# A change to a kernel

A Trainium2 kernel in raw Bass for eight cores. Each change is traced through the code before it is run; then its result is given, and at the end why.

## The inputs

From the reference program:

~~~python
kernel_name = 'mk_decoder_preln_d2_seqx_r4_8ad909'
~~~

The reference program's inputs, by name, type and shape, before any split over the cores:

~~~text
x: float32 [16, 128, 256]
ctx_1024: float32 [16, 128, 256]
mask_S2_ff1: float32 [128]
mask_BxS2_bk0: bool [16, 128]
L0_attn_Wq: float32 [256, 256]
L0_attn_Wk: float32 [256, 256]
L0_attn_Wv: float32 [256, 256]
L0_attn_Wo: float32 [256, 256]
L0_attn_bo: float32 [256]
L0_attn_rel_emb: float32 [17]
L0_xattn_Wq: float32 [256, 256]
L0_xattn_bq: float32 [256]
L0_xattn_Wk: float32 [256, 256]
L0_xattn_bk: float32 [256]
L0_xattn_Wv: float32 [256, 256]
L0_xattn_bv: float32 [256]
L0_xattn_Wo: float32 [256, 256]
L0_xattn_bo: float32 [256]
L0_ffn_gate_w: float32 [16, 256]
L0_ffn_w_gate_up: float32 [16, 256, 256]
L0_ffn_w_down: float32 [16, 128, 256]
L0_ffn_shared_w_gate: float32 [704, 256]
L0_ffn_shared_w_up: float32 [704, 256]
L0_ffn_shared_w_down: float32 [256, 704]
L0_ffn_shared_gate_w: float32 [1, 256]
L1_attn_Wq: float32 [256, 256]
L1_attn_Wk: float32 [256, 256]
L1_attn_Wv: float32 [512, 256]
L1_attn_Wg: float32 [512, 256]
L1_attn_Wgk1: float32 [32, 256]
L1_attn_Wgk2: float32 [256, 32]
L1_attn_bgk2: float32 [256]
L1_attn_Wout: float32 [256, 512]
L1_attn_rms_w: float32 [128]
L1_xattn_Wq: float32 [256, 256]
L1_xattn_bq: float32 [256]
L1_xattn_Wk: float32 [256, 256]
L1_xattn_bk: float32 [256]
L1_xattn_Wo: float32 [256, 256]
L1_xattn_bo: float32 [256]
L1_ffn_weight: float32 [256, 256]
L1_ffn_alpha: float32 [1]
L1_ffn_bias: float32 [256]
~~~

## The kernel

This version passes the check below. Parts that the changes do not touch are left out, as marked.

~~~python
from contextlib import ExitStack
import numpy as np
import concourse.bass as bass
from concourse import mybir
F32 = mybir.dt.float32
F32R = mybir.dt.float32r
I32 = mybir.dt.int32
U8 = mybir.dt.uint8
ALU = mybir.AluOpType
ACT = mybir.ActivationFunctionType
AX = mybir.AxisListType.X
NCORES = 8
# ... lines 13 to 18 left out
HD = D // H0
# ... lines 20 to 26 left out
VW = HD + 1
# ... lines 28 to 50 left out
N_CONST = _lay(CONST_AT, (("ident", P), ("quad", HC // 2), ("par", 2), ("means", 2 * P), ("trim", P), ("tri16", NE * NE), ("ones", P)))
# ... lines 52 to 64 left out
x_q_ps x_q km x_s_ps x_sum x_sum_low x_max x_max_low x_shift_low x_exp x_exp_low x_pT_ps x_pT x_o_ps x_inv x_part x_ctx0 x_ctx1 x_cT_ps x_cT x_out_ps
# ... lines 66 to 78 left out
def build(nc, A, out):
    with ExitStack() as ctx:
        def sb(name, shape, dt=F32):
            return ctx.enter_context(nc.sbuf_tensor("on_chip_" + name, shape, dt))
        S = {n: ctx.enter_context(nc.semaphore(n)) for n in SEMS}
        PS = ctx.enter_context(nc.psum_tensor("PS", [P, 8, 512], F32))
        X = sb("X", [P, T, D])
# ... lines 86 to 123 left out
        ident, quad, par, means, trim, ones = (const_of(n) for n in ("ident", "quad", "par", "means", "trim", "ones"))
# ... lines 125 to 138 left out
        va = sb("va", [P, T, H0, VW])
# ... lines 140 to 144 left out
        vx = sb("vx", [P, T, H0, VW])
        vlow = [sb(f"vlow{n}", [P, T, H0 // n, n * VW]) for n in (2, 4)]
        mx = sb("mx", [P, T, H0, 3])
# ... lines 148 to 211 left out
        L_A, L_X, L_E, L_G, L_M, L_F = range(LAYERS)
# ... lines 213 to 242 left out
        def ln_ps(layer, t):
            bank = own(t) if layer == L_X else (6 if layer == L_E else 4) + t
            return PS[:, bank, 0:D]
        def own(t):
            return 4 * t
        S_BANK = (1, 2, 7)
        PT_BANK = (5, 6)
        O_BANK = ((0, 3), (4, 3))
# ... lines 251 to 261 left out
        GQ = 4
        NQ = H0 // GQ
        def scores_of(n, level):
            at = {1: 0, 2: GQ * LV[1], 0: GQ * (LV[1] + LV[2])}[level]
            return sc2[n % 3][:, at:at + GQ * LV[level]].rearrange("p (h k) -> p h k", h=GQ)
        def pairs(t, q):
            n = t * NQ + q
            return 2 * n, 2 * n + 1
        @block.sync
        def _(sp):
# ... lines 272 to 290 left out
            sp.wait_ge(S["x_s_ps"], T * NQ)
# ... lines 292 to 308 left out
        def _(gp):
# ... lines 310 to 324 left out
            gp.affine_select(ident, zeros, [[-1, P]], ALU.not_equal, 1.0, base=0, channel_multiplier=1)\
# ... lines 326 to 330 left out
            gp.memset(va[:, :, :, HD:VW], 1.0).then_inc(S["filled"], 1)
            gp.memset(vx[:, :, :, HD:VW], 0.75).then_inc(S["filled"], 1)
# ... lines 333 to 346 left out
            def x_sum_low(t, q):
                n = t * NQ + q
                pair = scores_of(n, 1).rearrange("p h (k a) -> p h k a", a=2)
                gp.wait_ge(S["x_sum"], n + 1)
                gp.tensor_tensor(scores_of(n, 2), pair[:, :, :, 0], pair[:, :, :, 1], ALU.add)\
# ... lines 352 to 359 left out
            def x_shift_low(t, q):
                n = t * NQ + q
                for lv in (1, 2):
# ... lines 363 to 365 left out
                    gp.tensor_tensor(s, s, over(mx[:, t, GQ * q:GQ * (q + 1), lv], 2, LV[lv]), ALU.subtract)\
# ... lines 367 to 445 left out
        def _(act):
# ... lines 447 to 498 left out
            def x_exp(t, q):
                n = t * NQ + q
                act.wait_ge(S["x_max"], n + 1)
                for i in range(GQ):
                    k = act.activation(scores_of(n, 0)[:, i, :], PS[:, S_BANK[n % 3], i * P:(i + 1) * P], ACT.Exp,
                                       bias=mx[:, t, GQ * q + i, 0:1])
                k.then_inc(S["x_exp"], 1)
            def x_exp_low(t, q):
                n = t * NQ + q
# ... lines 508 to 661 left out
                act.wait_ge(S["g_z_ps"], t + 1)
                for c in range(DC):
                    k = act.activation(g_t1[t][:, c, :], PS[:, 2 + t, c * P:(c + 1) * P], ACT.Abs,
                                       bias=col("l_bgk", c), scale=1.0)
                k.then_inc(S["g_abs"], 1)
            def g_exp(t):
                act.wait_ge(S["g_abs"], t + 1)
                act.activation(g_t1[t], g_t1[t], ACT.Exp, scale=-1.0).then_inc(S["g_exp"], 1)
            def g_ln(t):
                act.wait_ge(S["g_exp"], t + 1)
                act.activation(g_t1[t], g_t1[t], ACT.Ln, bias=1.0).then_inc(S["g_ln"], 1)
            def g_values(t):
                act.wait_ge(S["g_v_ps"], t + 1)
                act.activation(g_v[t], PS[:, 4 + t, :], ACT.Copy).then_inc(S["g_v"], 1)
            def g_eq(t):
                act.wait_ge(S["g_dq"], t + 1)
                act.activation(g_zb[t], g_zb[t], ACT.Exp, scale=1.0 / GATE_NORM).then_inc(S["g_eq"], 1)
            def g_ek(t):
                act.wait_ge(S[f"g_dk{t}"], 1)
                act.activation(g_kx[t], g_kx[t], ACT.Exp, scale=1.0 / GATE_NORM).then_inc(S["g_ek"], 1)
            def g_silu(t):
                act.wait_ge(S["g_g_ps"], t + 1)
                act.activation(g_gate[t], PS[:, t, :], ACT.Silu).then_inc(S["g_gate"], 1)
            def g_squares(t):
                for n in range(2):
                    act.wait_ge(S["g_o_ps"], 2 * t + n + 1)
                    if n:
                        act.wait_ge(S["g_y"], 2 * t + 1)
                    act.activation(g_sq[t][:, 2 * n:2 * n + 2], turned(t, n).rearrange("p (h t) -> p h t", h=2),
                                   ACT.Square).then_inc(S["g_sq"], 1)
            def m_keys():
                act.wait_ge(S["m_kq_ps"], 1)
                act.activation(m_kq.rearrange("p c t k -> p (c t k)"), PS[:, 3, :], ACT.Copy, scale=-1.0)\
                    .then_inc(S["m_kq"], 1)
            def m_exp(t):
                act.wait_ge(S["m_low"], t + 1)
                act.activation(m_e[t], m_s[t], ACT.Exp, bias=m_low[:, t:t + 1], scale=-1.0,
                               accum_out=m_sum[:, t:t + 1]).then_inc(S["m_exp"], 1)
            def m_turned(t):
                act.wait_ge(S["m_pT_ps"], t + 1)
                act.activation(m_pT[t], PS[:, 4 + t, P:2 * P], ACT.Copy).then_inc(S["m_pT"], 1)
            exp_ln_table()
            copy_T(L_G,0)
            copy_T(L_G,1)
            m_keys()
            g_gk1(0)
            g_gk1(1)
            g_abs(0)
            g_exp(0)
            g_ln(0)
            g_qks(0)
            g_abs(1)
            g_exp(1)
            g_ek(0)
            g_ln(1)
            g_eq(0)
            g_eq(1)
            g_qks(1)
            g_ek(1)
            g_values(0)
            g_silu(0)
            g_values(1)
            g_squares(0)
            g_silu(1)
            g_squares(1)
            copy_T(L_M,0)
            exp_ln_table()
            copy_T(L_M,1)
            m_exp(0)
            m_exp(1)
            m_turned(0)
            m_turned(1)
            copy_T(L_F,0)
            copy_T(L_F,1)
        @block.tensor
        def _(pe):
            def product(ps, lhsT, rhs, chunks=DC):
                for c in range(chunks):
                    m = pe.matmul(ps, lhsT(c), rhs(c), start=(c == 0), stop=(c == chunks - 1))
                return m
# ... lines 742 to 747 stand in the diff
                    pe.wait_ge(S["x_pT"], 2 * T * NQ)
                for c in range(DC):
                    m = pe.transpose(ln_ps(layer, t)[:, c * P:(c + 1) * P], xn[:, t, c * P:(c + 1) * P], ident)
                m.then_inc(S["ln_T_ps"], 1)
            def a_q(t):
                pe.wait_ge(S["ln_T"], nth(L_A, t))
                pe.wait_ge(S["ld_aw"], DMA)
                for oc in range(DC):
                    m = product(PS[:, 6 + t, oc * P:(oc + 1) * P],
                                lambda c: a_wq[:, c, oc * P:(oc + 1) * P], lambda c: xnT[:, c, t, :])
                m.then_inc(S["a_q_ps"], 1)
            def a_k(t):
                pe.wait_ge(S["ln_T"], nth(L_A, t))
                pe.wait_ge(S["ld_aw"], DMA)
                for oc in range(DC):
                    m = product(PS[:, 4 + t, oc * P:(oc + 1) * P],
                                lambda c: a_wk[:, c, oc * P:(oc + 1) * P], lambda c: xnT[:, c, t, :])
                m.then_inc(S["a_k_ps"], 1)
            def a_values(t):
                pe.wait_ge(S["a_kh"], t + 1)
                pe.wait_ge(S["ld_aw2"], DMA)
                product(PS[:, 4 + t, D:2 * D], lambda c: xnT[:, c, t, :], lambda c: a_wv[:, c, :])\
                    .then_inc(S["a_v_ps"], 1)
            def a_scores(t):
                pe.wait_ge(S["masks"], 3)
                if t:
                    pe.wait_ge(S["a_v"], 2)
                    pe.wait_ge(S["a_qT"], 2)
                for r in range(PAIRS):
                    pe.matmul(a_bank(t, r), ident_r, hide4.rearrange("p h k -> p (h k)"), start=True, stop=False)
                pe.wait_ge(S["a_qT"], t + 1)
                pe.wait_ge(S["a_kh"], t + 1)
                for c in range(DC):
                    for r in range(PAIRS):
                        m = pe.matmul(a_bank(t, r)[:, c * 2 * P:(c + 1) * 2 * P], a_qT[of_pair(r), t, c, :],
                                      a_km[of_pair(r), t, c].rearrange("p h k -> p (h k)"), start=False,
                                      stop=(c == DC - 1))
                m.then_inc(S["a_s_ps"], 1)
            def a_turn(t, g):
                pe.wait_ge(S["a_exp"], t * 4 + g + 1)
                pe.wait_ge(S["a_top"], t * 4 + (3 if g < 2 else 4))
                for h in range(4 * g, 4 * g + 4):
                    m = pe.transpose(a_bank(t, g)[:, (h % 4) * P:(h % 4 + 1) * P], sc[:, t, h, :], ident)
                m.then_inc(S["a_pT_ps"], 1)
            def a_av(t, g):
                if g == 0:
                    pe.wait_ge(S["a_v"], t + 1)
                    pe.wait_ge(S["filled"], 3)
                pe.wait_ge(S["a_pT"], t * 4 + g + 1)
                for h in range(4 * g, 4 * g + 4):
                    m = pe.matmul(PS[:, own(t), h * VW:(h + 1) * VW], pT[:, g, (h % 4) * P:(h % 4 + 1) * P], va[:, t, h, :],
                                  start=True, stop=True)
                m.then_inc(S["a_o_ps"], 1)
            def a_ctx_T(t):
                pe.wait_ge(S["a_ctx"], t + 1)
                for c in range(DC):
                    m = pe.transpose(PS[:, own(t), c * P:(c + 1) * P], cx[:, t, c * P:(c + 1) * P], ident)
                m.then_inc(S["a_cT_ps"], 1)
            def a_out(t):
                pe.wait_ge(S["a_cT"], t + 1)
                product(PS[:, own(t), D:2 * D], lambda c: cxT[:, t, c, :], lambda c: a_wo[:, c, :])\
                    .then_inc(S["a_out_ps"], 1)
            def keys_of_context(w, bank, done):
                for oc in range(DC):
                    m = product(PS[:, bank, oc * D:(oc + 1) * D], lambda c: w[:, c, oc * P:(oc + 1) * P],
                                lambda c: ctxT[:, c, :, :].rearrange("p t k -> p (t k)"))
                m.then_inc(S[done], 1)
            def x_k():
                pe.wait_ge(S["ld_ctx"], DMA)
                pe.wait_ge(S["ld_xw"], DMA)
                pe.wait_ge(S["a_pT"], 2)
                keys_of_context(x_wk, 1, "x_k_ps")
            def x_v():
                pe.wait_ge(S["ld_ctx"], DMA)
                pe.wait_ge(S["ld_xw"], DMA)
                pe.wait_ge(S["a_pT"], 3)
                for t in range(T):
                    m = product(PS[:, 2, t * D:(t + 1) * D], lambda c: ctxT[:, c, t, :], lambda c: x_wv[:, c, :])
                m.then_inc(S["x_v_ps"], 1)
            def x_v_low():
                pe.wait_ge(S["x_k"], 1)
                pe.wait_ge(S["x_v"], 1)
                pe.wait_ge(S["a_pT"], 4)
                pe.wait_ge(S["ld_const2"], DMA)
                for n in range(2):
                    for t in range(T):
                        m = pe.matmul(PS[:, VL_BANK[n], t * D:(t + 1) * D].rearrange("p (h d) -> p h d", h=H0),
                                      means[:, n * P:(n + 1) * P], vx[:, t, :, 0:HD], start=True, stop=True)
                m.then_inc(S["x_vl_ps"], 1)
            def m_k():
                pe.wait_ge(S["ld_m"], DMA)
                pe.wait_ge(S["x_pT"], 2 * T * NQ - 1)
                keys_of_context(m_wk, 5, "m_k_ps")
            def m_values():
                pe.wait_ge(S["ld_m"], DMA)
                pe.wait_ge(S["x_exp"], T * NQ)
                for t in range(T):
                    m = product(PS[:, 2, t * D:(t + 1) * D], lambda c: ctxT[:, c, t, :], lambda c: m_wo[:, c, :])
                m.then_inc(S["m_v_ps"], 1)
            def x_q(t):
                pe.wait_ge(S["ln_T"], nth(L_X, t))
                for oc in range(DC):
                    m = product(PS[:, own(t), D + oc * P:D + (oc + 1) * P],
                                lambda c: x_wq[:, c, oc * P:(oc + 1) * P], lambda c: xnT[:, c, t, :])
                m.then_inc(S["x_q_ps"], 1)
            def x_scores(t, c):
                n = t * NQ + 2 * c
                pe.wait_ge(S["x_q"], t + 1)
                pe.wait_ge(S["km"], t * DC + c + 1)
# ... lines 857 to 863 stand in the diff
                for half in range(2):
                    lanes = slice(half * P // 2, (half + 1) * P // 2)
                    pe.matmul(PS[:, S_BANK[(n + half) % 3], :], xq[lanes, t, c, :],
                              km[lanes, t, c].rearrange("p h k -> p (h k)"), start=True, stop=True)\
                        .then_inc(S["x_s_ps"], 1)
            def x_turn(t, q, j):
                n = t * NQ + q
                m = pairs(t, q)[j]
                bank = PT_BANK[m % 2]
                pe.wait_ge(S["x_exp"], n + 1)
                pe.wait_ge(S["x_exp_low"], 2 * n + 2)
                if m < 2:
                    pe.wait_ge(S["a_pT"], 4 + bank % 4 + 1)
                else:
                    pe.wait_ge(S["x_pT"], m - 1)
                turns = [scores_of(n, 0)[:, 2 * j, :], scores_of(n, 0)[:, 2 * j + 1, :],
                         scores_of(n, 1)[:, 2 * j:2 * j + 2].rearrange("p h k -> p (h k)"),
                         scores_of(n, 2).rearrange("p h k -> p (h k)")]
                for i, probs in enumerate(turns[0:4 if j == 0 else 3]):
                    k = pe.transpose(PS[:, bank, i * P:(i + 1) * P], probs, ident)
                k.then_inc(S["x_pT_ps"], 1)
            def x_av(t, q, j):
                m = pairs(t, q)[j]
                bank = O_BANK[t][q // 2]
                if q == 0 and j == 0:
                    pe.wait_ge(S["x_v"], 1)
                    pe.wait_ge(S["x_vl"], 1)
                    pe.wait_ge(S["x_q"], t + 1)
                    pe.wait_ge(S["a_pT"], 2 * 4)
                if t and q == 2 and j == 0:
                    pe.wait_ge(S["x_part"], 2)
                pe.wait_ge(S["x_pT"], m + 1)
                h = GQ * q + 2 * j
                first = h % (H0 // 2)
                products = [(0, first, vx[:, t, h, :]), (0, first + 1, vx[:, t, h + 1, :]),
                            (1, first, vlow[0][:, t, h // 2, :]), (2, first, vlow[1][:, t, q, :])]
                for i, (level, head, values) in enumerate(products[0:4 if j == 0 else 3]):
                    o = (level * H0 // 2 + head) * VW
                    k = pe.matmul(PS[:, bank, o:o + VW * max(1, 2 * level)], pT2[:, m % 4, i * P:(i + 1) * P], values,
                                  start=True, stop=True)
                k.then_inc(S["x_o_ps"], 1)
            def x_ctx_T(t):
                pe.wait_ge(S[f"x_ctx{t}"], (4, 2)[t])
                for c in range(DC):
                    m = pe.transpose(PS[:, own(t), c * P:(c + 1) * P], cx[:, t, c * P:(c + 1) * P], ident)
                m.then_inc(S["x_cT_ps"], 1)
            def x_out(t):
                pe.wait_ge(S["x_cT"], t + 1)
                product(PS[:, own(t), D:2 * D], lambda c: cxT[:, t, c, :], lambda c: x_wo[:, c, :])\
                    .then_inc(S["x_out_ps"], 1)
            pe.wait_ge(S["filled"], 1)
            keep_warm(16, 0, xq[:, 0, 0, :])
            pe.wait_ge(S["masks"], 1)
            for t in range(T):
                ln_T(L_A, t)
            keep_warm(4, 0, xq[:, 0, 0, :])
            a_q(0)
            a_k(0)
            a_k(1)
            a_scores(0)
            a_values(0)
            a_values(1)
            a_q(1)
            a_turn(0,0)
            a_scores(1)
            a_av(0,0)
            a_turn(0,1)
            a_turn(0,2)
            a_turn(0,3)
            a_av(0,1)
            a_av(0,2)
            a_av(0,3)
            x_k()
            a_ctx_T(0)
            x_v()
            a_out(0)
            a_turn(1,0)
            a_turn(1,1)
            a_turn(1,2)
            x_v_low()
            ln_T(L_X,0)
            x_q(0)
# ... lines 946 to 961 stand in the diff
            x_av(0,0,1)
            x_scores(1,0)
            x_turn(0,2,0)
            x_av(0,1,0)
            x_turn(0,2,1)
            x_av(0,1,1)
            x_turn(0,3,0)
            x_av(0,2,0)
            x_turn(0,3,1)
            x_scores(1,1)
            x_turn(1,0,0)
            x_av(0,2,1)
            x_turn(1,0,1)
            x_av(0,3,0)
            x_av(0,3,1)
            x_turn(1,1,0)
            x_turn(1,1,1)
            x_av(1,0,0)
            x_av(1,0,1)
            x_turn(1,2,0)
            x_turn(1,2,1)
            x_av(1,1,0)
            x_ctx_T(0)
            x_av(1,1,1)
            x_av(1,2,0)
            x_out(0)
            x_turn(1,3,0)
            x_turn(1,3,1)
            x_av(1,2,1)
            x_av(1,3,0)
            x_av(1,3,1)
            m_k()
            x_ctx_T(1)
            ln_T(L_E,0)
            x_out(1)
            m_values()
            ln_T(L_E,1)
            keep_warm(6)
            def gate_up(b):
                n = rows_of(b)
                pe.wait_ge(S["w_low"], b + 1)
                if b == 0:
                    pe.wait_ge(S["e_xhigh"], T)
                if b >= NU:
                    pe.wait_ge(S["hh"], b - NU + 1)
                elif b == 2:
                    pe.wait_ge(S["m_v"], 1)
                halves = ((wgu_high, x_high), (wgu_low, x_high), (wgu_high, x_low))
                steps = [(w, x, c) for w, x in halves for c in range(DC)]
                for g in range(2) if n > FE // 2 else (slice(0, 2),):
                    for i, (w, x, c) in enumerate(steps):
                        if b == 0 and x is x_low and c == 0:
                            pe.wait_ge(S["e_xlow"], T)
                        ps = PS[0:n, b % NU, g * D:(g + 1) * D] if n > FE // 2 else PS[0:2 * n, b % NU, 0:T * P]
                        m = pe.matmul(ps, half_of(w[b % NW], b)[:, g, c, :], x[:, c, :, :].rearrange("p t k -> p (t k)"),
                                      start=(i == 0), stop=(i == len(steps) - 1))
                m.then_inc(S["gu_ps"], 1)
            def down_sum(b, t):
                e = b - NS
                return PS[:, 6 + t, 0:D] if plain(b) else PS[:, 4 + e % 2, t * D:(t + 1) * D]
            def plain_down(b):
                n = rows_of(b)
                pe.wait_ge(S["hh"], b + 1)
                if b >= NS:
                    pe.wait_ge(S["acc"], 1)
                for t in range(T):
                    m = pe.matmul(down_sum(b, t), hh[0:n, b % NH, t * P:(t + 1) * P], down_of(b),
                                  start=(b == 0 or b >= NS), stop=(b >= NS - 1))
                m.then_inc(S["d_ps"], 1)
            def down(b):
                e = b - NS
                pe.wait_ge(S["dn_low"], e + 1)
                pe.wait_ge(S["hh_low"], e + 1)
                if e >= 2:
                    pe.wait_ge(S["acc"], e)
                halves = ((hh_high, wdn_high), (hh_high, wdn_low), (hh_low, wdn_high))
                for t in range(T):
                    for i, (h, w) in enumerate(halves):
                        m = pe.matmul(down_sum(b, t), h[:, b % NW, t * P:(t + 1) * P], w[:, e % NDN],
                                      start=(i == 0), stop=(i == len(halves) - 1))
                m.then_inc(S["d_ps"], 1)
# ... lines 1043 to 1108 left out
                m.then_inc(S["g_a_ps"], 1)
            def g_attend(t):
                pe.wait_ge(S["g_at"], t + 1)
                pe.wait_ge(S["g_v"], t + 1)
                pe.wait_ge(S["g_min"], t + 1)
                for h in range(H1):
                    m = pe.matmul(turned(t, h // 2)[:, (h % 2) * P:(h % 2 + 1) * P], g_v[t][:, h * P:(h + 1) * P],
                                  g_at[t][:, h % 2, h // 2, :], start=True, stop=True)
                    if h % 2:
                        m.then_inc(S["g_o_ps"], 1)
            def g_sum(t):
                pe.wait_ge(S["g_sq"], 2 * t + 2)
                for h in range(H1):
                    m = pe.matmul(PS[:, 4 + t, 2 * D - H1 + h:2 * D - H1 + h + 1], g_sq[t][:, h, :], ones[:, 0:1], start=True,
                                  stop=True)
                m.then_inc(S["g_ss_ps"], 1)
            def g_out(t, n):
                pe.wait_ge(S["g_wo"], 1)
                pe.wait_ge(S["g_y"], 2 * t + 2 - n)
                if n == 0:
                    pe.wait_ge(S["g_sq"], 2 * t + 2)
                for h in (2 * n, 2 * n + 1):
                    m = pe.matmul(PS[:, (0 if n else 6) + t, (h % 2) * D:(h % 2 + 1) * D],
                                  g_gate[t][:, h * P:(h + 1) * P], l_wo[:, h, :], start=True, stop=True)
                m.then_inc(S["g_out_ps"], 1)
            def m_fold():
                pe.wait_ge(S["m_k"], 1)
                for oc in range(DC):
                    m = product(PS[:, 3, oc * D:(oc + 1) * D], lambda c: m_wq[:, c, oc * P:(oc + 1) * P],
                                lambda c: mkT[:, c].rearrange("p t k -> p (t k)"))
                m.then_inc(S["m_kq_ps"], 1)
            def m_bias():
                pe.wait_ge(S["m_hide"], 2)
                product(PS[:, 2, 0:D], lambda c: m_nbq[:, c, :], lambda c: mkT[:, c].rearrange("p t k -> p (t k)"))\
                    .then_inc(S["m_kb_ps"], 1)
            def m_scores(t):
                pe.wait_ge(S["m_kq"], 1)
                pe.wait_ge(S["ln_T"], nth(L_M, t))
                product(PS[:, 2 + t, 0:P], lambda c: xnT[:, c, t, :], lambda c: m_kq[:, c, t, :])\
                    .then_inc(S["m_s_ps"], 1)
            def m_turn(t):
                pe.wait_ge(S["m_exp"], t + 1)
                pe.transpose(PS[:, 4 + t, P:2 * P], m_e[t], ident).then_inc(S["m_pT_ps"], 1)
            def m_attend(t):
                pe.wait_ge(S["m_v"], 1)
                pe.wait_ge(S["m_pT"], t + 1)
                pe.matmul(PS[:, 6 + t, D:2 * D], m_pT[t], m_v[:, t, :], start=True, stop=True).then_inc(S["m_o_ps"], 1)
            def f_out(t):
                pe.wait_ge(S["w_step"], 5)
                pe.wait_ge(S["ln_T"], nth(L_F, t))
                product(PS[:, 2 + t, 0:D], lambda c: xnT[:, c, t, :], lambda c: f_w[:, c, :]).then_inc(S["f_out_ps"], 1)
            def gap_warm(n):
                pe.wait_ge(S["acc"], NE - 1)
                keep_warm(n, 5)
            m_bias()
            m_fold()
            gap_warm(5)
            ln_T(L_G,0)
            gap_warm(4)
            ln_T(L_G,1)
            g_gk1(0)
            g_qks(0)
            g_z(0)
            g_gk1(1)
            g_qks(1)
            g_z(1)
            g_values(0)
            g_values(1)
            g_gates(0)
            g_gates(1)
            g_scores(0)
            g_scores(1)
            g_attend(0)
            keep_warm(0)
            g_attend(1)
            g_sum(0)
            g_out(0,1)
            g_out(0,0)
            g_sum(1)
            g_out(1,1)
# ... lines 1189 to 1194 stand in the diff
            m_turn(0)
            m_turn(1)
            m_attend(0)
            m_attend(1)
            keep_warm(1)
            keep_warm(2)
            keep_warm(1)
            keep_warm(0)
            ln_T(L_F,0)
            ln_T(L_F,1)
            f_out(0)
            f_out(1)
            keep_warm(2)
        @block.vector
        def _(dv):
            def ln_stats(layer, t):
                i = nth(layer, t) - 1
                if layer:
                    dv.wait_ge(S["x_done"], nth(layer - 1, t))
                dv.bn_stats(ln_st[:, i, :], X[:, t]).then_inc(S["ln_stats"], 1)
                dv.wait_ge(S["ln_stats"], i + 1)
                dv.bn_aggr(ln_mv[:, i, :], ln_st[:, i, :]).then_inc(S["ln_aggr"], 1)
                dv.wait_ge(S["ln_aggr"], i + 1)
                dv.tensor_scalar(ln_var[:, i:i + 1], ln_mv[:, i, 1:2], EPS, None, ALU.add).then_inc(S["ln_var"], 1)
            def ln_apply(layer, t):
                i = nth(layer, t) - 1
                dv.wait_ge(S["ln_rstd"], i + 1)
                dv.tensor_scalar(xn[:, t], X[:, t], ln_mv[:, i, 0:1], ln_rs[:, i:i + 1], ALU.subtract, ALU.mult)\
                    .then_inc(S["ln_xn"], 1)
            def norm(layer):
                for t in range(T):
                    ln_stats(layer, t)
                for t in range(T):
                    ln_apply(layer, t)
            def a_split(t):
                dv.wait_ge(S["ld_const"], 2 * DMA)
                dv.wait_ge(S["a_k_ps"], t + 1)
                dv.tensor_tensor(a_km[:, t], over(two(PS[:, 4 + t, 0:D]), 2, 2), over(over(par, 1, DC), 3, P), ALU.mult)\
                    .then_inc(S["a_kh"], 1)
            def a_lowest(t, g):
                dv.wait_ge(S["a_s_ps"], t + 1)
                dv.wait_ge(S["rel"], 1)
                for h in range(4 * g, 4 * g + 4):
                    k = dv.tensor_tensor_reduce(sc[:, t, h, :], a_score(t, h), nA[:, :], 1.0, -BIG, ALU.mult, ALU.max,
                                                top[:, t, h:h + 1])
                k.then_inc(S["a_top"], 1)
                if not by_pool(t, g):
                    dv.wait_ge(S["a_top"], t * 4 + g + 1)
                    dv.tensor_scalar(low[:, t, 4 * g:4 * g + 4], top[:, t, 4 * g:4 * g + 4], -float(HD) ** -0.5, None,
                                     ALU.mult).then_inc(S["a_low"], 1)
            def a_norm(t):
                dv.wait_ge(S["a_o_ps"], (t + 1) * 4)
                o = PS[:, own(t), 0:H0 * VW].rearrange("p (h d) -> p h d", h=H0)
                dv.reciprocal(o_inv[:, t].unsqueeze(2), o[:, :, HD:VW]).then_inc(S["a_inv"], 1)
                dv.wait_ge(S["a_inv"], t + 1)
                dv.tensor_tensor(cx[:, t].rearrange("p (h d) -> p h d", h=H0), o[:, :, 0:HD],
                                 over(o_inv[:, t], 2, HD), ALU.mult).then_inc(S["a_ctx"], 1)
            def a_add(t):
                dv.wait_ge(S["a_out_ps"], t + 1)
                dv.wait_ge(S["biased"], t + 1)
                dv.tensor_tensor(X[:, t], PS[:, own(t), D:2 * D], X[:, t], ALU.add).then_inc(S["x_done"], 1)
            def x_values():
                dv.wait_ge(S["filled"], 4)
                dv.wait_ge(S["vlow_filled"], 8)
                dv.wait_ge(S["ld_rows"], DMA)
                dv.wait_ge(S["x_v_ps"], 1)
                for t in range(T):
                    k = dv.tensor_tensor(vx[:, t, :, 0:HD], heads(PS[:, 2, t * D:(t + 1) * D]), heads(row("x_bv")),
                                         ALU.add)
                k.then_inc(S["x_v"], 1)
            def heads(ap):
                return ap.rearrange("p (h d) -> p h d", h=H0)
            def x_values_low():
                dv.wait_ge(S["vlow_filled"], 8)
                dv.wait_ge(S["x_vl_ps"], 1)
                for n, v in enumerate(vlow):
                    heads_at_once = 2 * (n + 1)
                    w = P // heads_at_once
                    means_of = PS[:, VL_BANK[n], :].rearrange("p (t g i d) -> p t g i d", t=T, g=H0 // heads_at_once,
                                                         i=heads_at_once)
                    for i in range(heads_at_once):
                        k = dv.tensor_copy(v[i * w:(i + 1) * w, :, :, i * VW:i * VW + HD],
                                           means_of[i * w:(i + 1) * w, :, :, i])
                k.then_inc(S["x_vl"], 1)
            def x_gate():
                dv.wait_ge(S["x_sig"], 2)
                dv.tensor_scalar(col("x_sm"), col("x_sm"), 1.0, None, ALU.add).then_inc(S["x_sigmoid"], 1)
                dv.wait_ge(S["x_sigmoid"], 1)
                dv.reciprocal(col("x_sm"), col("x_sm")).then_inc(S["x_sigmoid"], 1)
# ... lines 1284 to 1301 stand in the diff
                dv.wait_ge(S["x_sum"], n + 1)
                dv.tensor_reduce(best[:, :, 1], scores_of(n, 1), AX, ALU.max).then_inc(S["x_max_low"], 1)
                dv.wait_ge(S["x_sum_low"], n + 1)
                dv.tensor_reduce(best[:, :, 2], scores_of(n, 2), AX, ALU.max).then_inc(S["x_max_low"], 1)
            def x_norm(t, half):
                dv.wait_ge(S["x_o_ps"], 2 * (t * NQ + 2 * half + 2))
                n = 2 * t + half + 1
                o = PS[:, O_BANK[t][half], 0:8 * 3 * VW].rearrange("p (l h d) -> p h l d", h=8, l=3)
                dv.reciprocal(o2_inv[:, half].unsqueeze(3), o[:, :, :, HD:VW]).then_inc(S["x_inv"], 1)
                dv.wait_ge(S["x_inv"], n)
                if t:
                    dv.wait_ge(S["x_ctx0"], 2 * half + 2)
                dv.tensor_tensor(o2_part[:, half], o[:, :, :, 0:HD], over(o2_inv[:, half], 3, HD), ALU.mult)\
                    .then_inc(S["x_part"], 1)
                if t == 0:
                    return
                dv.wait_ge(S["x_part"], n)
                dv.tensor_reduce(cx[:, t, half * P:(half + 1) * P].rearrange("p (h d) -> p h d", h=8),
                                 o2_part[:, half].rearrange("p h l d -> p h d l"), AX, ALU.add)\
                    .then_inc(S["x_ctx1"], 1)
            def x_add(t):
                dv.wait_ge(S["x_out_ps"], t + 1)
                dv.wait_ge(S["biased"], T + t + 1)
                dv.scalar_tensor_tensor(out=X[:, t], in0=PS[:, own(t), D:2 * D], scalar=col("x_sm"), in1=X[:, t],
                                        op0=ALU.mult, op1=ALU.add).then_inc(S["x_done"], 1)
            for v in vlow:
                dv.memset(v[:, :, :, :], 0.0).then_inc(S["vlow_filled"], 1)
            dv.wait_ge(S["vlow_filled"], 2)
            for n, v in zip((2, 4), vlow):
                for i in range(n):
                    rows_at = slice(i * P // n, (i + 1) * P // n)
                    dv.memset(v[rows_at, :, :, i * VW + HD:(i + 1) * VW], 3.0).then_inc(S["vlow_filled"], 1)
            dv.wait_ge(S["ld_x"], DMA)
            norm(L_A)
            def e_x_low(t):
                dv.wait_ge(S["e_xhigh"], t + 1)
                dv.tensor_tensor(x_low[:, :, t, :], two(ln_ps(L_E, t)), x_high.bitcast(F32)[:, :, t, :], ALU.subtract)\
                    .then_inc(S["e_xlow"], 1)
            a_split(0)
            a_split(1)
            a_lowest(0,0)
            a_lowest(0,1)
            a_lowest(0,2)
            a_lowest(0,3)
            a_lowest(1,0)
            a_lowest(1,1)
            a_lowest(1,2)
            a_lowest(1,3)
            a_norm(0)
            x_values()
            a_add(0)
            ln_stats(L_X,0)
# ... lines 1354 to 1387 stand in the diff
            x_add(0)
            ln_stats(L_E,0)
            x_norm(1,1)
            ln_apply(L_E,0)
            x_add(1)
            ln_stats(L_E,1)
            e_x_low(0)
            ln_apply(L_E,1)
            e_x_low(1)
            def route():
                dv.wait_ge(S["logits"], 1)
                dv.tensor_reduce(l1[:, :], lg[:, :, 0:NE], AX, ALU.max).then_inc(S["top1"], 1)
                dv.wait_ge(S["top1"], 1)
                dv.tensor_tensor(lg_exp[:, :, :], lg[:, :, 0:NE], over(l1[:, :], 2, NE), ALU.subtract)\
                    .then_inc(S["shift_l"], 1)
                yield
                for t in range(T):
                    li, lj = over(lg[:, t, 0:NE], 2, NE), over(lg[:, t, 0:NE], 1, NE)
                    dv.tensor_tensor(cmp[:, t], lj, li, ALU.is_gt)
                    dv.tensor_tensor(cmq[:, t], lj, li, ALU.is_equal).then_inc(S["ranked"], 1)
                    yield
                dv.wait_ge(S["ranked"], T)
                for t in range(T):
                    k = dv.tensor_tensor(cmq[:, t], cmq[:, t], tri16, ALU.mult)
                k.then_inc(S["ranked"], 1)
                yield
                dv.wait_ge(S["ranked"], T + 1)
                dv.tensor_tensor(cmp.rearrange("p a b c -> p (a b c)"), cmp.rearrange("p a b c -> p (a b c)"),
                                 cmq.rearrange("p a b c -> p (a b c)"), ALU.add).then_inc(S["ranked"], 1)
                yield
                dv.wait_ge(S["ranked"], T + 2)
                dv.tensor_reduce(rank[:, :, :], cmp, AX, ALU.add).then_inc(S["ranked"], 1)
                yield
                dv.wait_ge(S["ranked"], T + 3)
                dv.wait_ge(S["exp_l"], 1)
                dv.scalar_tensor_tensor(out=comb[:, :, 0:NE], in0=rank[:, :, :], scalar=2.0, in1=lg_exp[:, :, :],
                                        op0=ALU.is_lt, op1=ALU.mult).then_inc(S["selected"], 1)
                dv.wait_ge(S["expg"], 1)
                dv.tensor_scalar(comb[:, :, NE:NE + 1], comb[:, :, NE:NE + 1], 1.0, None, ALU.add)\
                    .then_inc(S["selected"], 1)
                dv.wait_ge(S["selected"], 1)
                dv.tensor_reduce(wsum[:, :], comb[:, :, 0:NE], AX, ALU.add).then_inc(S["selected"], 1)
                dv.wait_ge(S["selected"], 2)
                dv.reciprocal(comb[:, :, NE:NE + 1], comb[:, :, NE:NE + 1]).then_inc(S["comb"], 1)
                yield
                dv.wait_ge(S["selected"], 3)
                dv.reciprocal(wsum[:, :], wsum[:, :]).then_inc(S["selected"], 1)
                dv.wait_ge(S["selected"], 4)
                dv.tensor_tensor(comb[:, :, 0:NE], comb[:, :, 0:NE], over(wsum[:, :], 2, NE), ALU.mult)\
                    .then_inc(S["comb"], 1)
                yield
            def ternary_step():
                dv.wait_ge(S["ld_m"], DMA)
                dv.tensor_reduce(f_stat[:, 0:1], f_w.rearrange("p c n -> p (c n)"), AX, ALU.add,
                                 apply_absolute_value=True).then_inc(S["w_tot"], 1)
            def ternary_limits():
                dv.wait_ge(S["w_mean"], 1)
                dv.tensor_scalar(f_stat[:, 1:2], PS[:, 5, 0:1], 1.0 / (D * D), 0.7, ALU.mult, ALU.mult)\
                    .then_inc(S["w_step"], 1)
                dv.wait_ge(S["w_step"], 1)
                dv.tensor_scalar(f_stat[:, 2:3], f_stat[:, 1:2], -1.0, None, ALU.mult).then_inc(S["w_step"], 1)
            def ternary():
                fw, flt = f_w.rearrange("p c n -> p (c n)"), x_wq.rearrange("p c n -> p (c n)")
                dv.wait_ge(S["w_step"], 2)
                dv.tensor_scalar(flt, fw, f_stat[:, 2:3], None, ALU.is_lt).then_inc(S["w_step"], 1)
                dv.wait_ge(S["w_step"], 3)
                dv.scalar_tensor_tensor(out=fw, in0=fw, scalar=f_stat[:, 1:2], in1=flt, op0=ALU.is_gt,
                                        op1=ALU.subtract).then_inc(S["w_step"], 1)
                dv.wait_ge(S["w_step"], 4)
                dv.tensor_scalar(fw, fw, col("f_alpha"), None, ALU.mult).then_inc(S["w_step"], 1)
            def prepare():
                dv.wait_ge(S["ld_gla"], 6 * DMA)
                dv.tensor_scalar(l_wo[:, :, :], l_wo[:, :, :], col("l_rms"), None, ALU.mult).then_inc(S["g_wo"], 1)
                yield
                dv.tensor_scalar(m_hide.rearrange("p t k -> p (t k)"), pad4[:, :].bitcast(U8), BIG, None, ALU.mult)\
                    .then_inc(S["m_hide"], 1)
                for c in range(DC):
                    k = dv.tensor_scalar(m_nbq[:, c, :], ones, col("m_bq", c), -1.0, ALU.mult, ALU.mult)
                k.then_inc(S["m_hide"], 1)
                yield
# ... lines 1468 to 1665 left out
def constants():
    p, k = np.arange(P)[:, None], np.arange(P)[None, :]
    e = np.arange(NE)
    pieces = {
        "ident": p == k,
# ... lines 1671 to 1723 left out
    for core in range(NCORES):
# ... lines 1725 to 1739 left out
~~~

## The check

Each version is built for the chip and then run in the instruction-level simulator with its race detector on. The run must end, and the outputs must be finite and agree with the reference within bounds. A version can fail by a data race, a semaphore race, a deadlock, NaN or inf, wrong values, a read of memory that it has not written, or a refusal by the build. The simulator fills memory that was never written with NaN and refuses most reads of bytes that still belong to an earlier tile.

## Change 1, to the kernel above

~~~diff
--- before.py
+++ after.py
@@ -742,6 +742,8 @@
             def keep_warm(n, bank=0, operand=ident):
                 for _ in range(n):
                     pe.matmul(PS[:, bank, 0:P], operand, operand, start=True, stop=True)
+            def fill(bank):
+                pe.matmul(PS[:, bank, 8 * 3 * VW:8 * 3 * VW + 96], ident, ident[:, 0:96], start=True, stop=True)
             def ln_T(layer, t):
                 pe.wait_ge(S["ln_xn"], nth(layer, t))
                 if layer == L_E:
@@ -857,7 +859,6 @@
                 if n == 0:
                     pe.wait_ge(S["x_vl"], 1)
                 else:
-                    pe.wait_ge(S["x_sum"], n - 1)
                     pe.wait_ge(S["x_exp"], n - 1)
                 if n == 2:
                     pe.wait_ge(S["a_pT"], 4 + 4)
@@ -946,16 +947,24 @@
             a_av(1,0)
             a_turn(1,3)
             x_scores(0,0)
+            fill(3)
             a_av(1,1)
             a_av(1,2)
+            fill(3)
             a_av(1,3)
+            fill(3)
             a_ctx_T(1)
+            fill(3)
             a_out(1)
+            fill(3)
             x_turn(0,0,0)
+            fill(3)
             x_scores(0,1)
+            fill(3)
             x_turn(0,0,1)
             ln_T(L_X,1)
             x_turn(0,1,0)
+            fill(3)
             x_av(0,0,0)
             x_q(1)
             x_turn(0,1,1)
@@ -1189,6 +1198,7 @@
             g_out(1,0)
             keep_warm(14,2)
             ln_T(L_M,0)
+            keep_warm(3,2)
             ln_T(L_M,1)
             m_scores(0)
             m_scores(1)
@@ -1284,18 +1294,15 @@
                 dv.wait_ge(S["x_sigmoid"], 2)
                 dv.tensor_scalar(row("x_bo"), row("x_bo"), 2.0, col("x_sm"), ALU.mult, ALU.mult)\
                     .then_inc(S["x_bias"], 1)
-            def x_pair(t, q):
+            def x_max(t, q):
                 n = t * NQ + q
                 dv.wait_ge(S["x_s_ps"], n + 1)
                 if n >= 3:
                     dv.wait_ge(S["x_pT_ps"], 2 * (n - 2))
-                pair = PS[:, S_BANK[n % 3], :].rearrange("p (h k a) -> p h k a", h=GQ, a=2)
+                s = PS[:, S_BANK[n % 3], :].rearrange("p (h k) -> p h k", h=GQ)
+                pair = s.rearrange("p h (k a) -> p h k a", a=2)
                 dv.tensor_reduce(scores_of(n, 1), pair, AX, ALU.add).then_inc(S["x_sum"], 1)
-            def x_max(t, q):
-                n = t * NQ + q
-                dv.wait_ge(S["x_s_ps"], n + 1)
-                dv.tensor_reduce(mx[:, t, GQ * q:GQ * (q + 1), 0], PS[:, S_BANK[n % 3], :].rearrange("p (h k) -> p h k", h=GQ),
-                                 AX, ALU.max, negate=True).then_inc(S["x_max"], 1)
+                dv.tensor_reduce(mx[:, t, GQ * q:GQ * (q + 1), 0], s, AX, ALU.max, negate=True).then_inc(S["x_max"], 1)
             def x_max_low(t, q):
                 n = t * NQ + q
                 best = mx[:, t, GQ * q:GQ * (q + 1)]
@@ -1354,34 +1361,26 @@
             x_gate()
             ln_apply(L_X,0)
             x_values_low()
-            x_pair(0,0)
             x_max(0,0)
             x_max_low(0,0)
             a_norm(1)
-            x_pair(0,1)
             x_max(0,1)
             x_max_low(0,1)
             a_add(1)
             ln_stats(L_X,1)
             ln_apply(L_X,1)
-            x_pair(0,2)
             x_max(0,2)
             x_max_low(0,2)
-            x_pair(0,3)
             x_max(0,3)
             x_max_low(0,3)
-            x_pair(1,0)
             x_max(1,0)
             x_max_low(1,0)
-            x_pair(1,1)
             x_max(1,1)
             x_max_low(1,1)
-            x_pair(1,2)
             x_max(1,2)
             x_max_low(1,2)
             x_norm(0,0)
             x_norm(0,1)
-            x_pair(1,3)
             x_max(1,3)
             x_max_low(1,3)
             x_norm(1,0)
~~~

### Trace

1. The diff, hunk by hunk.
   - PE, `fill(bank)`: a new matmul with no semaphore, writing `PS[:, bank, 8*3*VW : 8*3*VW+96]` from `ident`.
   - PE, `x_scores`: drops `pe.wait_ge(S["x_sum"], n - 1)` and keeps `x_exp >= n - 1`.
   - PE schedule: eight `fill(3)` calls between `x_scores(0,0)` and `x_av(0,0,0)`.
   - PE schedule: `keep_warm(3,2)` between `ln_T(L_M,0)` and `ln_T(L_M,1)`, writing bank 2, columns 0:128.
   - DVE: `x_pair` is merged into `x_max`; semaphores `x_sum` and `x_max`, banks `S_BANK`, buffers `sc2` and `mx`.
   - DVE schedule: the eight `x_pair` calls disappear.

2. Shapes. `a_turn` takes g = 0..3 with four heads each, so H0 = 16. The xnT products run over DC chunks of P, and `PS[:, 2, t*D:(t+1)*D]` for two tiles fills a 512-column bank, so D = 256, HD = 16, VW = 17. Then 8\*3\*17 = 408 and `fill` writes columns 408..503. In bytes that is 1632 to 2016, inside the 2048 of one bank. The operands are 128x128 and 128x96 in fp32 from SBUF, the output is fp32 PSUM on 128 partitions. `keep_warm` uses the same `ident` on both sides, and `ident` has been used by `ln_T` and `a_turn` already. The instruction is legal.

3. Does `fill(3)` hit bank 3 while another engine reads it? The Trainium skill, on PSUM, says two engines in one bank and quadrant collide even at disjoint columns, so columns 408+ give no protection alone. The earlier users of bank 3 must be found. `a_bank` is left out, but the waits show its pattern: `x_k` writes bank 1 after `a_pT >= 2`, `x_v` bank 2 after 3, and `PT_BANK` 5 and 6 wait for 6 and 7. So group (0,3) holds bank 3, released at `a_pT >= 4`. `x_v_low`, earlier on PE, has `pe.wait_ge(S["a_pT"], 4)`. That copy is finished before any fill, and the exps and `a_lowest` reads that preceded `a_turn(0,3)` are finished too through `a_exp` and `a_top`.

4. `VL_BANK` is also left out and may include bank 3. Its readers are the copies in `x_values_low`, whose last one increments `x_vl`. The first `fill(3)` comes after `x_scores(0,0)`, where n = 0 takes the branch `pe.wait_ge(S["x_vl"], 1)`. VectorE is strict FIFO, with the increment on the last copy, so all six copies have read by then. This holds whichever banks `VL_BANK` names.

5. During the fills, who else uses bank 3? In PE order from the first fill: `a_av(1,1..3)`, `a_ctx_T(1)` and `a_out(1)` write bank 4; `x_turn(0,0,0)` bank 5, `x_scores(0,1)` banks 7 and 1, `x_turn(0,0,1)` bank 6, `ln_T(L_X,1)` bank 4, `x_turn(0,1,0)` bank 5. None produces data in bank 3, so no ACT or DVE reader of it is pending. The next producer is `x_av(0,2,0)` with `O_BANK[0][1]` = 3, well after the last fill. Its reader `x_norm(0,1)` waits for `x_o_ps >= 16`, reached only by later matmuls. The TensorE page says MATMULs start and complete in program order, so the fills have landed before those increments.

6. Can a fill damage values or accumulate bits in bank 3? `x_av` writes at most (16+4)\*17+68 = 408 columns, and `x_norm` reads `0:8*3*VW`. Every product in `x_av` is a single matmul with `start=True`, and no group is open across a fill call, since calls stand between whole functions. The zero region cleared by a fill costs nothing.

7. The dropped `x_sum` wait. The bank of score group n is read by three instructions: the sum, the max, the exps. `x_scores(t,c)` overwrites the banks of groups n-3 and n-2.
   - n = 2 (first): banks 7 and 1; bank 1 held group 0; the wait is `x_exp >= 1`.
   - n = 4 (middle): n%3 = 1 and 2, so banks 2 and 7, old groups 1 and 2; the wait is `x_exp >= 3`, groups 0..2.
   - n = 6 (last): banks 1 and 2, old groups 3 and 4; the wait is `x_exp >= 5`, groups 0..4.

   Does `x_exp` also cover the sum? `x_exp` has `act.wait_ge(S["x_max"], n + 1)`, and the max is issued right after the sum on VectorE. In the FIFO of that engine the sum has finished when the max increments. The chain sum, max, exp, PE is therefore complete. It is the same chain that already protected the max's own read, for which PE never had a direct wait.

8. The merged `x_max`. Lost with the separate function is only the second, identical `x_s_ps >= n + 1`. The wait `x_pT_ps >= 2*(n-2)` for n >= 3 stays before the sum: for n = 3 it needs 2, both turns of group 0, the previous user of `sc2[0]`; for n = 7 it needs 10, through group 4, which owned `sc2[1]`. In the old schedule each `x_pair(t,q)` stood directly before `x_max(t,q)`, at (0,0), (0,1) and on to (1,3). The DVE instruction stream is therefore unchanged. The view `s` is `p h k` with k = 128, and `pair` splits it into 64 by 2, matching `scores_of(n, 1)`. All eight calls of the removed name are gone in the shown schedule.

9. Counters. `x_sum` still gets one increment per group and `x_sum_low` and `x_max_low` wait for n + 1. `x_max` likewise. `x_s_ps` totals 8, which `sp.wait_ge(S["x_s_ps"], T * NQ)` needs. No semaphore gained an incrementer.

10. Deadlock? `fill` and `keep_warm` neither wait nor increment, one wait was removed, and no order among the waiting instructions changed. No new cycle can arise.

11. `keep_warm(3,2)`. `keep_warm(14,2)` already writes the same columns of bank 2 just earlier on PE. Between the two stands only `ln_T(L_M,0)`, in bank 4 by `ln_ps`, so no fresh reader of bank 2 can exist. The next writer is `m_scores(0)` into `PS[:, 2, 0:P]`, starting its group with `start` at c = 0, as `product` shows, and its readers need `m_s_ps`. Program order on PE keeps the warm writes before it.

12. Weighing. The riskiest new access is the first `fill(3)` against VectorE's reads of the low-level means, closed by `pe.wait_ge(S["x_vl"], 1)` in `x_scores(0,0)`. The removed `x_sum` wait is implied by `x_exp` through `x_max`. No fault was found; what remains open is a bank 3 reader in left-out code. The forecast is a pass.

Verdict before the run: it passes the check (chance of passing: 94 in 100).

### Result

The version passed the check.

## Why change 1 passed

A near version failed with a data race:

~~~text
PsumBankConflict: PSUM bank conflict (core 0): DVE READ(PS) and the earlier PE WRITE(PS) both use PSUM bank 4, partitions 0-31, and nothing orders them: the earlier instruction is PE instruction #159 and engine DVE is only synchronized with PE instructions through #158.
Prior Instruction I-1077 :  PE Matmult out=[dt.float32@PS_set+2456:[[4096, 128], [1, 96]]] in=[dt.float32@on_chip_const_set:[[902, 128], [1, 96]], dt.float32@on_chip_const_set:[[902, 128], [1, 128]]] start_tensor_calc=True stop_tensor_calc=True tile_size=(128, 128) tile_position=(0, 0) 
[cut]
~~~

From that version to this one:

~~~diff
--- before.py
+++ after.py
@@ -948,23 +948,23 @@
             a_turn(1,3)
             x_scores(0,0)
+            fill(3)
             a_av(1,1)
-            fill(4)
             a_av(1,2)
-            fill(4)
+            fill(3)
             a_av(1,3)
-            fill(4)
+            fill(3)
             a_ctx_T(1)
+            fill(3)
             a_out(1)
-            fill(4)
+            fill(3)
             x_turn(0,0,0)
-            fill(4)
+            fill(3)
             x_scores(0,1)
-            fill(4)
+            fill(3)
             x_turn(0,0,1)
             ln_T(L_X,1)
             x_turn(0,1,0)
-            fill(4)
+            fill(3)
             x_av(0,0,0)
-            fill(4)
             x_q(1)
             x_turn(0,1,1)
~~~

The risk is a `fill`: a PE write with no semaphore. A reader that waits for an increment issued before the fill is not ordered with it, unless PE has waited for that reader's completion before the fill.

The near version shows this. Its PE write starts at `PS_set+2456`, and 2456 = 4\*512 + 408, so it is a `fill(4)`. Bank 4 is `own(1)`. The likely pair is the `fill(4)` after `a_av(1,3)` and a read in `a_norm(1)`, whose `a_o_ps` wait is met by that `a_av`. This fits "only synchronized with PE instructions through #158". The message names no function, and the fill after `a_out(1)` faces `a_add(1)` in the same way. Disjoint columns did not help: the detector works by bank and partitions, and the Trainium skill's PSUM page also gives bank and quadrant as the rule.

Here every fill goes to bank 3. Its next producer is `x_av(0,2,0)`, through `O_BANK = ((0, 3), (4, 3))`, after the last fill. Its reader `x_norm(0,1)` waits for `x_o_ps` 8, an increment issued after every fill. The earlier low-level means are closed by `pe.wait_ge(S["x_vl"], 1)` in `x_scores(0,0)`, ahead of the first fill.

The dropped `x_sum` wait is implied: the max follows the sum on VectorE, `x_exp` waits for `x_max`, and PE waits for `x_exp`.

The trace in hindsight. The forecast was right. Step 5 decided it: no reader of bank 3 is pending while the fills run. Steps 4 and 7 closed the two other real risks, the low-level means and the removed wait.

Step 5 holds one false number: "`x_norm(0,1)` waits for `x_o_ps >= 16`". The wait is 2\*(0\*4 + 2\*1 + 2) = 8, reached at `x_av(0,3,1)`. That is still after the last fill, so the conclusion stands. Step 10 counts one removed wait. With the duplicate `x_s_ps` wait of step 8 the diff removes two, and removing these waits cannot make a deadlock in this kernel, where semaphores are only incremented and waited on with `wait_ge`.

Step 3 inferred `a_bank` from the waits, because its definition is left out. Step 4 avoided needing `VL_BANK`. The pass settles, for the simulator, the doubt about a bank 3 reader in left-out code; a chip run is not run.

To carry over. When filler matmuls without a semaphore are added, check the whole PSUM bank, not only the columns: each ScalarE or VectorE read or write in that bank and quadrant must be ordered with the filler, for example because PE has waited for its completion before the filler, or because it waits for the increment of a matmul issued after the filler.
